# A change to a kernel

A Trainium2 kernel in raw Bass. Each change is traced through the code before it is run; then its result is given, and at the end why.

## The inputs

From the reference program:

~~~python
kernel_name = 'mk_adaln_attn_ffn_d1_seqx_r4_40bc87'
~~~

The reference program's inputs, by name, type and shape:

~~~text
x: float32 [64, 64, 1024]
cond_128: float32 [64, 128]
fside_S_0: float32 [64]
L0_cond_W0: float32 [128, 128]
L0_cond_b0: float32 [128]
L0_cond_W1: float32 [128, 128]
L0_cond_b1: float32 [128]
L0_cond_W2: float32 [128, 8]
L0_cond_b2: float32 [8]
L0_cond_weight: float32 [8, 64, 64, 1]
L0_cond_bias_k: float32 [8, 64]
L0_attn_Wq: float32 [1024, 32, 32]
L0_attn_bq: float32 [32, 32]
L0_attn_Wk: float32 [1024, 32, 1]
L0_attn_bk: float32 [32, 1]
L0_attn_Wv: float32 [1024, 32, 1]
L0_attn_bv: float32 [32, 1]
L0_cond2_weight: float32 [64, 16, 9]
L0_cond2_c_weight: float32 [64, 128]
L0_ffn_packed_weight: uint8 [512, 1024]
L0_ffn_scale: float32 []
L0_ffn_zero_point: float32 []
L0_ffn_bias: float32 [1024]
~~~

## The kernel

This version passes the check below. Parts that the changes do not touch are left out, as marked.

~~~python
import concourse.bass as bass
from concourse import mybir
from contextlib import ExitStack
F32 = mybir.dt.float32
F32R = mybir.dt.float32r
I32 = mybir.dt.int32
U8 = mybir.dt.uint8
U16 = mybir.dt.uint16
ALU = mybir.AluOpType
ACT = mybir.ActivationFunctionType
AX = mybir.AxisListType
P = 128
B, S, D = 64, 64, 1024
DH, NH = 32, 32
KE = 8
R = D // P
G, CG = 4, 16
TAPS, PAD = 9, 4
UB = 4
TU = 2
UT = UB * S
TN = UB // TU
NU = B // UB
NT = NU * TU
SLOTS = 16
SLICES = P // KE
W3 = 3 * DH
MW = P + 1
HALF = D // 2
ZLIM = 1000.0
NXT = 2
NXN = 3
NZ = 7
NP = NU + 1
AT = {}
NCOLS = 0
for _name, _n in (("cond", B), ("w0", P), ("w1", P), ("w2", KE), ("b0", 1), ("b1", 1), ("cbias", G), ("scale", 1), ("zero", 1), ("own", 4), ("b2", KE), ("mixb", P), ("brow", W3)):
    AT[_name] = slice(NCOLS, NCOLS + _n)
    NCOLS += _n
def block_program(nc, xt_in, xc_in, cols, mix_w, wq, wvk, conv_w, ctx_w, packed_t, xn_in, bias_in, out):
    ctx = ExitStack()
    with ctx:
        def sb(name, shape, dt=F32):
            return ctx.enter_context(nc.sbuf_tensor(name, shape, dt))
        def ps(name):
            return ctx.enter_context(nc.psum_tensor(name, [P, 512], F32))
        def sem(name):
            return ctx.enter_context(nc.semaphore(name))
# ... lines 49 to 52 left out
        o_c = sb("o_c", [P, 2, UB, G, DH])
        c_hi = sb("c_hi", [P, UB, G, MW], F32R)
        c_lo = sb("c_lo", [P, UB, G, MW], F32R)
        w3 = sb("w3", [P, R, W3])
        z_own = sb("z_own", [P, 3, TU, W3])
        qkv_bias = sb("qkv_bias", [P, TU, W3])
        prob = sb("prob", [P, TU, DH, DH])
        k_sb = sb("k_sb", [P, TU, DH])
        k_max = sb("k_max", [P, TU])
        k_min = sb("k_min", [P, TU])
        top2 = sb("top2", [P, TU, DH])
        den = sb("den", [P, TU, DH])
        rden = sb("rden", [P, TU, DH])
        o_sb = sb("o_sb", [P, 2, TU, DH])
        o_first = sb("o_first", [P, TU, P + 2])
        u_sb = sb("u_sb", [P, 2, UB * P])
        u_hi = sb("u_hi", [P, 2, R, UT], F32R)
        u_lo = sb("u_lo", [P, 2, R, UT], F32R)
        w_ffn = sb("w_ffn", [P, R, D], F32R)
        cw = sb("cw", [P, 2, G, P])
        cw_hi = sb("cw_hi", [P, 2, G, P], F32R)
        cw_lo = sb("cw_lo", [P, 2, G, P], F32R)
        mix_t = sb("mix_t", [P, NT, S])
        packed = sb("packed", [P, R, HALF], U8)
        low4 = sb("low4", [P, R, HALF], U8)
        ctx_sb = sb("ctx_sb", [P, G, P])
        rest_hi = sb("rest_hi", [P, P], F32R)
        rest_lo = sb("rest_lo", [P, P], F32R)
        ident = sb("ident", [P, P])
        ones = sb("ones", [P, P])
        cols_sb = sb("cols_sb", [P, NCOLS])
        cond_sb, w0_sb, w1_sb, w2_sb, b0_sb, b1_sb, cbias_sb, sc, zero, own, b2_all, mixb_all, brow_all = (
            cols_sb[:, at] for at in AT.values())
        b2_sb = b2_all[0:B, :]
        mixb_sb = mixb_all[0:KE, :]
        brow_sb = brow_all[0:NH, :]
        h_sb = sb("h_sb", [P, 2, B])
        att = sb("att", [B, 2, KE])
        att_s = sb("att_s", [B, 3])
        att_r = sb("att_r", [B, SLICES, KE])
        att_t = sb("att_t", [P, 4, B])
        mix_bias = sb("mix_bias", [P, NT])
        u_bias = sb("u_bias", [P, G, B])
        cbs = sb("cbs", [P, G])
        zp = sb("zp", [P, 5])
        zi = sb("zi", [P, 1], I32)
        flag = sb("flag", [1, 2], I32)
        bias3 = sb("bias3", [P, W3])
        wq_home = [xt[:, 1, :, :].rearrange("p r t -> p (r t)")] + [xn[:, c, :, :].rearrange("p t l -> p (t l)") for c in range(3)]
        sel = o_c[:, :, :, :, :].rearrange("p i n g d -> p (i n g d)").rearrange("p (q r c) -> p q r c", r=R, c=CG)
        z_late = low4[:, :, :].rearrange("p r q -> p (r q)").bitcast(F32)[:, 0:4 * TU * W3].rearrange("p (a t w) -> p a t w", a=4, t=TU)
        mixw = prob[:, 0, 0:8, :].rearrange("p d e -> p (d e)").rearrange("p (q i) -> p q i", i=S)
        p_f = [ps("p_f0"), ps("p_f1")]
        p_conv = [ps("p_conv0"), ps("p_conv1")]
        p_ut = [ps("p_ut0"), ps("p_ut1")]
        p_sm = [ps("p_sm0"), ps("p_sm1")]
        p_mixed = p_ut + p_f
        def qkv(a):
            return p_sm[a % 2][:, 0:TU * W3].rearrange("p (t w) -> p t w", t=TU)
        def z_ps(a):
            if a in (2, 3):
                return p_f[1][:, 0:TU * W3]
            if a in (5, 6):
                return p_sm[1][:, TU * W3:2 * TU * W3]
            return p_sm[(a + (a >= NZ)) % 2][:, TU * W3:2 * TU * W3]
        def z_sb(a):
            return z_own[:, a % NZ, :, :] if a % NZ < 3 else z_late[:, a % NZ - 3, :, :]
        def top(a):
            return p_sm[a % 2][:, TU * W3:TU * W3 + TU * DH].rearrange("p (t d) -> p t d", t=TU)
        def num(a):
            return p_sm[a % 2][:, TU * W3 + TU * DH:TU * W3 + 2 * TU * DH].rearrange("p (t d) -> p t d", t=TU)
        def o_val(k):
            if k < TU:
                return o_first[:, k, 1:P + 1].rearrange("p (d j) -> p d j", j=4)[:, :, 0]
            return o_sb[:, (k // TU) % 2, k % TU, :]
        def copies(p, g):
            return ((p_f[0], p_ut[0], p_ut[1], p_f[0]), (p_f[0], p_sm[0]) * 2)[p][g][:, 0:TN * MW].rearrange("p (n m) -> p n m", n=TN)
        def col3(a):
            return p_sm[a % 2][:, 4 * W3:5 * W3]
        o_dram = nc.dram_tensor("o_dram", [NU, UT, DH], F32).ap()
# ... lines 133 to 139 left out
        s_pk = sem("s_pk")
        s_x = [sem(f"s_xt{i}") for i in range(NXT)]
        s_xn = [sem(f"s_xn{i}") for i in range(NXN)]
        s_bias = sem("s_bias")
        s_xc = [sem(f"s_xcl{i}") for i in range(2)]
        s_out = [sem(f"s_out{i}") for i in range(NXN)]
        s_ow = sem("s_ow")
        s_oc = [sem(f"s_oc{i}") for i in range(2)]
        s_ident = sem("s_ident")
        s_ones = sem("s_ones")
        s_oz = sem("s_oz")
        s_sel = sem("s_sel")
        s_rep = sem("s_rep")
        s_cwh = sem("s_cwh")
        s_cwl = sem("s_cwl")
        s_pe0 = sem("s_pe0")
        s_act0 = sem("s_act0")
        s_att = sem("s_att")
        s_mixb = sem("s_mixb")
        s_b3 = sem("s_b3")
        s_mixed = sem("s_mixed")
        s_mixt = sem("s_mixt")
        s_w3 = sem("s_w3")
        s_col = sem("s_col")
        s_colc = sem("s_colc")
        s_zp = sem("s_zp")
        s_cbs = sem("s_cbs")
        s_flag = sem("s_flag")
        s_rest = sem("s_rest")
        s_nib = sem("s_nib")
        s_wf = sem("s_wf")
        s_wfp = sem("s_wfp")
        s_cb = sem("s_cb")
        s_ub = sem("s_ub")
        s_z = sem("s_z")
        s_zc = sem("s_zc")
        s_mix = sem("s_mix")
        s_qb = sem("s_qb")
        s_qkv = sem("s_qkv")
        s_top = sem("s_top")
        s_score = sem("s_score")
        s_sub = sem("s_sub")
        s_exp = sem("s_exp")
        s_den = sem("s_den")
        s_pv = sem("s_pv")
# ... lines 185 to 202 left out
        def unit_of(p):
            return max(p - 1, 0)
        def batches(p):
            return range(TN * p, TN * p + TN) if p < TU else range(UB)
        def added(p, g):
            return G * p + g + 1 if p <= TU else 3 * G + 3 * (G * (p - 3) + g + 1)
        def lowered(p, g):
            return G * p + g + 1 if p < TU else G * p + g - 1
        def rows_of(v, p, g):
            n = batches(p)
            return v[:, n[0]:n[-1] + 1, g, :]
        def columns(v, p):
            return v[:, 0:len(batches(p)) * P]
        def ut_view(v, p, g):
            n = batches(p)
            return v[:, unit_of(p) % 2, :, n[0] * S:n[-1] * S + S].rearrange("p r (n g c) -> p g n r c", n=len(n), g=G)[:, g, :, :, :]
        def weights(nibble, half):
            return w_ffn[:, :, 512 * half:512 * half + 512].rearrange("p r (q e) -> p r q e", e=2)[:, :, :, nibble]
        Z_SLOT = (0, 2)
        CONV_SLOT = (3, 5, 7, 9)
        UT_SLOT = (6, 8, 10, 12)
        MIX_SLOT = 6
        @block.sync
        def _(eng):
            def load_x(u):
                if u >= NXT:
                    eng.wait_ge(s_z, u - NXT + 1)
                eng.dma_start(xt[:, u % NXT, :, :], xt_in[u]).then_inc(s_x[u % NXT], 16)
            def load_n(u):
                if u >= NXN:
                    eng.wait_ge(s_out[u % NXN], 32 * (u // NXN))
                eng.dma_start(xn[:, u % NXN, :, :], xn_in[u].rearrange("t p l -> p t l")).then_inc(s_xn[u % NXN], 16)
            def load_c(u):
                if u >= 2:
                    eng.wait_ge(s_cl, lowered(u - 1, G - 1))
                eng.dma_start(xc[:, u % 2, :, :, :], xc_in[u]).then_inc(s_xc[u % 2], 16)
            def store(k):
                u, t = k // TU, k % TU
                eng.wait_ge(s_res, 2 * k + 2)
                eng.dma_start(out[u, t], xn[:, u % NXN, t, :]).then_inc(s_out[u % NXN], 16)
            def save_o(a, t):
                eng.wait_ge(s_o, TU * a + t + 1)
                eng.dma_start(o_dram[a, t * P:(t + 1) * P, :], o_sb[:, a % 2, t, :]).then_inc(s_ow, 16)
            def spread_o(a):
                eng.wait_ge(s_ow, 32 * a)
                eng.wait_ge(s_add, added(max(a - 1, 1), G - 1))
                for r in range(R if a > 1 else R // 2):
                    eng.dma_start(o_c[r * CG:(r + 1) * CG, a % 2, :, :, :].rearrange("c n g d -> c (n g) d"),
                                  o_dram[a].rearrange("(k c) d -> c k d", c=CG)).then_inc(s_oc[a % 2], 16)
            def load_wq(n, r, c, at):
                eng.dma_start(wq_home[c][:, at:at + len(r) * D], wq[:, r[0]:r[-1] + 1, :]).then_inc(s_wq[n], 16)
# ... lines 254 to 264 left out
            eng.dma_start(cw[:, :, :, :], conv_w).then_inc(s_cw, 16)
            eng.dma_start(ctx_sb[:, :, :], ctx_w).then_inc(s_ctx, 16)
            load_x(2)
            load_c(0)
# ... lines 269 to 275 left out
            for i in range(1, NU + 2):
                d = i - 2
                if 0 <= d - 1 < NU:
                    store(TU * (d - 1) + 1)
                if 2 <= i and i + 5 < NU:
                    load_x(i + 5)
                if i < NU:
                    save_o(i, 0)
                    save_o(i, 1)
                    spread_o(i)
                    if i < NU - 1:
                        load_c(i + 1)
                    if i < NXN:
                        eng.wait_ge(s_w3, 2 * i + 4)
                    load_n(i)
                if 0 <= d < NU:
                    store(TU * d)
            store(NT - 1)
            for n in range(NXN):
                eng.wait_ge(s_out[n], 32 * len(range(n, NU, NXN)))
        @block.gpsimd
        def _(eng):
            eng.memset(ident[:, :], 0.0).then_inc(s_ident, 1)
            eng.wait_ge(s_ident, 1)
            eng.affine_select(out=ident[:, :], in_=ident[:, :], compare_op=ALU.not_equal, fill=1.0,
                              base=0, pattern=[[-1, P]], channel_multiplier=1).then_inc(s_ident, 1)
            eng.memset(ones[:, :], 1.0).then_inc(s_ones, 1)
            eng.memset(o_first[:, :, :], 0.0).then_inc(s_oz, 1)
            heads = wq_home[2][:, D:2 * D].rearrange("p (d h) -> p d h", h=NH)
            eng.wait_ge(s_wq[2], 16)
            eng.tensor_tensor(heads[:, :, 0:NH // 2], heads[:, :, 0:NH // 2], heads[:, :, NH // 2:NH], ALU.add).then_inc(s_half, 1)
            eng.wait_ge(s_nib, 1)
            eng.wait_ge(s_zp, 5)
            eng.tensor_scalar(weights(0, 1), low4[:, :, 256:512], zp[:, 4:5], None, ALU.add).then_inc(s_wfp, 1)
            eng.wait_ge(s_cw, 16)
            eng.tensor_copy(cw_hi[:, :, :, :], cw[:, :, :, :]).then_inc(s_cwh, 1)
            eng.wait_ge(s_cwh, 1)
            eng.tensor_tensor(cw_lo[:, :, :, :], cw[:, :, :, :], cw_hi[:, :, :, :].bitcast(F32), ALU.subtract).then_inc(s_cwl, 1)
            def add_o(p, g):
                b = unit_of(p)
                x4 = xc[:, b % 2, :, g, 1:MW].rearrange("p n (d j) -> p n d j", j=4)
                x0 = xc[:, b % 2, :, g, 0:P].rearrange("p n (d j) -> p n d j", j=4)
                o = o_c[:, b % 2, :, g, :]
                if g == 0:
                    eng.wait_ge(s_xc[b % 2], 16 * (b // 2 + 1))
                    eng.wait_ge(s_oc[b % 2], 16 * R * ((b + 1) // 2))
                else:
                    eng.wait_ge(s_add, added(p, g - 1))
                eng.tensor_tensor(x4[:, :, :, 0:3], x4[:, :, :, 0:3], o.unsqueeze(3).broadcast_to([P, UB, DH, 3]), ALU.add).then_inc(s_add, 1)
                if p == TU:
                    return
# ... lines 327 to 329 left out
            def c_low(p, g):
                if p >= TU:
                    eng.wait_ge(s_add, added(p, min(g + 1, G - 1)))
                eng.wait_ge(s_ch, G * p + g + 1)
                if p >= TU:
                    eng.wait_ge(s_conv, G * (p - 1) + g + 1)
                eng.tensor_tensor(rows_of(c_lo, p, g), rows_of(xc[:, unit_of(p) % 2, :, :, :], p, g),
                                  rows_of(c_hi, p, g).bitcast(F32), ALU.subtract).then_inc(s_cl, 1)
            def x_bias(k):
                u = k // TU
                if k % TU == 0 and u:
                    eng.wait_ge(s_add, added(u + 1, G - 1))
                eng.wait_ge(s_xn[u % NXN], 16 * (u // NXN + 1))
                if k == 0:
                    eng.wait_ge(s_bias, 16)
                x = xn[:, u % NXN, k % TU, :]
                eng.tensor_tensor(x, x, bias_n[:, :], ALU.add).then_inc(s_xb, 1)
            def x_o(k):
                u, t = k // TU, k % TU
                eng.wait_ge(s_xb, k + 1)
                eng.wait_ge(s_o, k + 1)
                runs = xn[:, u % NXN, t, :].rearrange("p (d e) -> p d e", d=DH)
                eng.tensor_tensor(runs, runs, o_val(k).unsqueeze(2).broadcast_to([P, DH, D // DH]), ALU.add).then_inc(s_xo, 1)
            for p in range(NP):
                if p < TU:
# ... lines 355 to 357 left out
                    x_o(p)
                else:
                    add_o(p, 0)
                    add_o(p, 1)
                    if p > TU:
                        c_low(p, 0)
                    add_o(p, 2)
                    if p > TU:
                        c_low(p, 1)
                    add_o(p, 3)
                    c_low(p, 2)
                    c_low(p, 3)
                    for t in range(TU):
                        x_bias(TU * unit_of(p) + t)
                        x_o(TU * unit_of(p) + t)
        @block.scalar
        def _(eng):
            eng.dma_start(mixw, mix_w).then_inc(s_mw, 16)
            for n, bias in enumerate((b0_sb, b1_sb)):
                eng.wait_ge(s_pe0, n + 1)
                eng.activation(h_sb[:, n, :], p_sm[0][:, 64 * n:64 * n + 64], ACT.Gelu, bias=bias).then_inc(s_act0, 1)
            eng.wait_ge(s_att, 2)
            eng.activation(att[:, 1, :], att[:, 0, :], ACT.Exp, scale=-1.0, bias=att_s[:, 0:1], accum_out=att_s[:, 1:2]).then_inc(s_act0, 1)
            for j in range(4):
                eng.wait_ge(s_mixed, j + 1)
                eng.activation(mix_t[:, :, CG * j:CG * j + CG].rearrange("p t s -> p s t"),
                               p_mixed[j][:, :].rearrange("p (s t) -> p s t", t=NT), ACT.Copy).then_inc(s_mixt, 1)
            def convert_weights(half, part):
                eng.wait_ge(s_nib, half + 1)
                eng.wait_ge(s_zp, 5)
                eng.activation(weights(half, part), (low4, packed)[half][:, :, 256 * part:256 * part + 256], ACT.Identity, bias=zp[:, 4:5]).then_inc(s_wf, 1)
            def z_copy(a):
                eng.wait_ge(s_z, a + 1)
                if a >= NZ:
                    eng.wait_ge(s_mix, a - NZ + 1)
                if a == 0:
                    for t in range(TU):
                        ins = eng.activation(z_sb(0)[:, t, :], p_conv[t][:, 0:W3], ACT.Copy)
                    ins.then_inc(s_zc, 1)
                else:
                    eng.activation(z_sb(a).rearrange("p t w -> p (t w)"), z_ps(a), ACT.Copy).then_inc(s_zc, 1)
            def exp(a, t):
                eng.wait_ge(s_sub, TU * a + t + 1)
                flat = prob[:, t, :, :].rearrange("p d e -> p (d e)")
                eng.activation(flat, flat, ACT.Exp, scale=float(DH) ** -0.5).then_inc(s_exp, 1)
            def c_high(p, g):
                eng.wait_ge(s_add, added(p, g))
                if p == TU and g == 0:
                    eng.wait_ge(s_edge, 2)
                if p >= TU:
                    eng.wait_ge(s_conv, G * (p - 1) + g + 1)
                eng.activation(rows_of(c_hi, p, g), rows_of(xc[:, unit_of(p) % 2, :, :, :], p, g), ACT.Copy).then_inc(s_ch, 1)
            def u_copy(p, g):
                eng.wait_ge(s_conv, G * p + g + 1)
                if G * p + g >= 2:
                    eng.wait_ge(s_ut, G * p + g - 1)
                for i, n in enumerate(batches(p)):
                    bat = UB * unit_of(p) + n
                    ins = eng.activation(u_sb[:, g % 2, i * P:(i + 1) * P], p_conv[g % 2][:, i * P:(i + 1) * P], ACT.Identity,
                                         bias=u_bias[:, g, bat:bat + 1], scale=sc)
                ins.then_inc(s_u, 1)
            def u_high(p, g):
                eng.wait_ge(s_ut, G * p + g + 1)
                b = unit_of(p)
                if b >= 2:
                    eng.wait_ge(s_f, 4 * (b - 1))
                eng.activation(ut_view(u_hi, p, g), columns(p_ut[g % 2], p).rearrange("p (n r c) -> p n r c", n=len(batches(p)), r=R), ACT.Copy).then_inc(s_uh, 1)
            eng.wait_ge(s_ident, 2)
            eng.activation(sel[:, :, :, :], ident[:, :].rearrange("p (q c) -> p q c", c=CG).unsqueeze(2).broadcast_to([P, TN * G, R, CG]), ACT.Copy).then_inc(s_sel, 1)
            z_copy(0)
            convert_weights(0, 0)
# ... lines 429 to 470 left out
            for r in range(R // 2, R):
                eng.dma_start(o_c[r * CG:(r + 1) * CG, 1, :, :, :].rearrange("c n g d -> c (n g) d"),
                              o_dram[1].rearrange("(k c) d -> c k d", c=CG)).then_inc(s_oc[1], 16)
            exp(2, 0)
            z_copy(5)
            for p in range(TU, NP):
# ... lines 477 to 497 left out
                u_high(p, 2)
                if b > 1 and a + 1 < NU:
                    exp(a + 1, 0)
                u_high(p, 3)
# ... lines 502 to 504 left out
        def _(eng):
            eng.wait_ge(s_small, 16)
            eng.wait_ge(s_pe0, 3)
            eng.scalar_tensor_tensor(out=att[:, 0, :], in0=p_sm[0][0:B, 128:128 + KE], scalar=-1.0, in1=b2_sb, op0=ALU.mult, op1=ALU.subtract).then_inc(s_att, 1)
            eng.wait_ge(s_att, 1)
            eng.tensor_reduce(att_s[:, 0:1], att[:, 0, :], AX.X, ALU.min).then_inc(s_att, 1)
            eng.wait_ge(s_act0, 3)
            eng.reciprocal(att_s[:, 2:3], att_s[:, 1:2]).then_inc(s_att, 1)
            eng.wait_ge(s_att, 3)
            eng.tensor_scalar(att_r[:, :, :], att[:, 1, :].unsqueeze(1).broadcast_to([B, SLICES, KE]), att_s[:, 2:3], None, ALU.mult).then_inc(s_att, 1)
            eng.wait_ge(s_pe0, 4)
            eng.tensor_tensor(att_t[:, :, :], p_sm[0][:, 192:192 + B].unsqueeze(1).broadcast_to([P, 4, B]),
                              own.unsqueeze(2).broadcast_to([P, 4, B]), ALU.mult).then_inc(s_att, 1)
            def sum_heads(n, r, c, at, count=NH):
                eng.wait_ge(s_wq[n], 16)
                eng.tensor_reduce(w3[:, r[0]:r[-1] + 1, 0:DH],
                                  wq_home[c][:, at:at + len(r) * D].rearrange("p (t d h) -> p t d h", t=len(r), h=NH)[:, :, :, 0:count],
                                  AX.X, ALU.add).then_inc(s_w3, len(r))
# ... lines 523 to 549 left out
            def down(v):
                return v.unsqueeze(2).broadcast_to([P, DH, DH])
            def along(v):
                return v.unsqueeze(1).broadcast_to([P, DH, DH])
            def bias_of_qkv(a):
                if a == 0:
                    eng.wait_ge(s_col, 1)
                for t in range(TU):
                    eng.scalar_tensor_tensor(out=qkv_bias[:, t, :], in0=col3(a if a else 1), scalar=mix_bias[:, TU * a + t:TU * a + t + 1],
                                             in1=bias3[:, :], op0=ALU.mult, op1=ALU.add).then_inc(s_qb, 1)
                if a == 0:
                    eng.tensor_copy(col3(0), col3(1)).then_inc(s_colc, 1)
            def softmax_top(a):
# ... lines 563 to 565 left out
                eng.wait_ge(s_qb, TU * (a + 1))
                eng.tensor_tensor(k_sb[:, :, :], qkv(a)[:, :, 2 * DH:W3], qkv_bias[:, :, 2 * DH:W3], ALU.add).then_inc(s_qkv, 1)
                eng.tensor_tensor(qkv(a)[:, :, 0:2 * DH], qkv(a)[:, :, 0:2 * DH], qkv_bias[:, :, 0:2 * DH], ALU.add).then_inc(s_qkv, 1)
                q, k = qkv(a)[:, :, 0:DH], k_sb[:, :, :]
                eng.wait_ge(s_qkv, 2 * a + 1)
                for dst, op in ((k_max, ALU.max), (k_min, ALU.min)):
# ... lines 572 to 578 left out
            def score(a, t):
                eng.tensor_tensor(prob[:, t, :, :], down(qkv(a)[:, t, 0:DH]), along(k_sb[:, t, :]), ALU.mult).then_inc(s_score, 1)
            def subtract(a, t):
                eng.wait_ge(s_score, TU * a + t + 1)
                eng.wait_ge(s_top, 5 * a + 5)
                eng.tensor_tensor(prob[:, t, :, :], prob[:, t, :, :], down(top(a)[:, t, :]), ALU.subtract).then_inc(s_sub, 1)
            def sum_exp(a, t):
                eng.wait_ge(s_exp, TU * a + t + 1)
                eng.tensor_reduce(den[:, t, :], prob[:, t, :, :], AX.X, ALU.add).then_inc(s_den, 1)
            def times_v(a, t):
                eng.wait_ge(s_den, TU * a + t + 1)
                eng.tensor_tensor(prob[:, t, :, :], prob[:, t, :, :], along(qkv(a)[:, t, DH:2 * DH]), ALU.mult).then_inc(s_pv, 1)
            def sum_v(a, t):
                eng.wait_ge(s_pv, TU * a + t + 1)
                eng.tensor_reduce(num(a)[:, t, :], prob[:, t, :, :], AX.X, ALU.add).then_inc(s_num, 1)
# ... lines 594 to 607 left out
            def add_first(p, g):
                if p == 0 and g == 0:
                    eng.wait_ge(s_xc[0], 16)
                eng.wait_ge(s_rep, G * p + g + 1)
                x = rows_of(xc[:, 0, :, :, :], p, g)
                eng.tensor_tensor(x, copies(p, g), x, ALU.add).then_inc(s_add, 1)
            def add_edges():
                eng.wait_ge(s_xc[1], 16)
                eng.wait_ge(s_oc[1], 16 * R)
                for rows, at in ((slice(0, 64), 1), (slice(64, P), 0)):
                    x = xc[rows, 1, :, :, at:at + P].rearrange("p n g (d j) -> p n g d j", j=4)[:, :, :, :, 3 * at]
                    eng.tensor_tensor(x, x, o_c[rows, 1, :, :, :], ALU.add).then_inc(s_edge, 1)
            def c_low(p, g):
                eng.wait_ge(s_ch, G * p + g + 1)
                eng.wait_ge(s_conv, G * (p - 1) + g + 1)
                eng.tensor_tensor(rows_of(c_lo, p, g), rows_of(xc[:, unit_of(p) % 2, :, :, :], p, g),
                                  rows_of(c_hi, p, g).bitcast(F32), ALU.subtract).then_inc(s_cl1, 1)
            def u_low(p, g):
                eng.wait_ge(s_uh, G * p + g + 1)
                eng.tensor_tensor(ut_view(u_lo, p, g), columns(p_ut[g % 2], p).rearrange("p (n r c) -> p n r c", n=len(batches(p)), r=R),
                                  ut_view(u_hi, p, g).bitcast(F32), ALU.subtract).then_inc(s_ul, 1)
            def finish(k, half):
                eng.wait_ge(s_f, 2 * k + half + 1)
                if half == 0:
                    eng.wait_ge(s_xo, k + 1)
                    eng.wait_ge(s_xb, k + 1)
                x = xn[:, (k // TU) % NXN, k % TU, 512 * half:512 * half + 512]
                eng.tensor_tensor(x, p_f[half][:, :], x, ALU.add).then_inc(s_res, 1)
            def attend(a, t):
                sum_exp(a, t)
                times_v(a, t)
                sum_v(a, t)
                divide(a, t)
            def scores(a):
                softmax_top(a)
                for t in range(TU):
                    score(a, t)
                    subtract(a, t)
# ... lines 646 to 710 left out
            for i in range(3, NU + 2):
# ... lines 712 to 733 left out
                if b < NU:
                    u_low(b + 1, 2)
                    u_low(b + 1, 3)
            finish(NT - 1, 1)
        @block.tensor
        def _(eng):
            mm = eng.matmul
            def keep_busy(bank, n):
                for _ in range(n):
                    mm(bank[:, 0:P], ones[:, :], ones[:, :], start=True, stop=True)
            def project(a, t, half=None):
                if t == 0 and not half:
                    eng.wait_ge(s_x[a % NXT], 16 * (a // NXT + 1))
                    if a == 1:
                        eng.wait_ge(s_colc, 1)
                    if a in (3, 6):
                        eng.wait_ge(s_zc, a)
                    if a == 4:
                        eng.wait_ge(s_add, TU * G)
                    if a in (4, 5):
                        eng.wait_ge(s_o, TU * (a - 3))
                    if a >= NZ:
                        eng.wait_ge(s_o, TU * (a - 4))
                for r in range(R) if half is None else range(4 * half, 4 * half + 4):
                    last = mm(z_ps(a)[:, t * W3:(t + 1) * W3], xt[:, a % NXT, r, t * P:(t + 1) * P], w3[:, r, :], start=(r == 0), stop=(r == R - 1))
                if t == TU - 1 and half != 0:
                    last.then_inc(s_z, 1)
            def mix(a):
                eng.wait_ge(s_zc, a + 1 if a < 2 else 5 if a == 2 else min(a + 4, NU))
                if a >= 2:
                    eng.wait_ge(s_o, TU * (a - 1))
                for t in range(TU):
                    for h in range(2):
                        rows = slice(h * S, h * S + S)
                        last = mm(qkv(a)[rows, t, :], mix_t[rows, TU * a + t, :], z_sb(a)[rows, t, :], start=True, stop=True)
                last.then_inc(s_mix, 1)
            def conv(p, g):
                if p == 0 and g == 0:
                    eng.wait_ge(s_cwl, 1)
                if G * p + g >= 2:
                    eng.wait_ge(s_u, G * p + g - 1)
                if p == TU and g < 2:
                    eng.wait_ge(s_cl1, g + 1)
                else:
                    eng.wait_ge(s_cl, lowered(p, g))
                n = 0
                for shift in range(2):
                    for w, src in ((cw_hi, c_hi), (cw_hi, c_lo), (cw_lo, c_hi)):
                        last = mm(columns(p_conv[g % 2], p), w[:, shift, g, :], rows_of(src, p, g)[:, :, shift:shift + P], start=(n == 0), stop=(n == 5))
                        n += 1
                last.then_inc(s_conv, 1)
            def transpose_u(p, g):
                eng.wait_ge(s_u, G * p + g + 1)
                if G * p + g >= 2:
                    eng.wait_ge(s_ul, G * p + g - 1)
                else:
                    eng.wait_ge(s_add, g + 2)
                for n in range(len(batches(p))):
                    last = eng.transpose(p_ut[g % 2][:, n * P:(n + 1) * P], u_sb[:, g % 2, n * P:(n + 1) * P], ident[:, :])
                last.then_inc(s_ut, 1)
            def product(k, half, r, u, **flags):
                t = k % TU
                return mm(p_f[half][:, :], u[:, (k // TU) % 2, r, t * P:(t + 1) * P], w_ffn[:, r, 512 * half:512 * half + 512], **flags)
            def open_bank(k, half):
                if k:
                    eng.wait_ge(s_res, 2 * k + half - 1)
                elif half == 0:
                    eng.wait_ge(s_add, TU * G - 1)
                else:
                    eng.wait_ge(s_zc, 4)
                product(k, half, 0, u_hi, start=True, stop=False)
            def linear(k, slot):
                half, n = slot // 4, slot % 4
                if slot == 0:
                    if k == 0:
                        eng.wait_ge(s_wf, 2)
                        eng.wait_ge(s_rest, 2)
                    eng.wait_ge(s_ul, G * (k + 1 if k < TU else k // TU + 2))
                    open_bank(k, 0)
                for r in (2 * n, 2 * n + 1):
                    if r:
                        product(k, half, r, u_hi, start=False, stop=False)
                    if r < R - 1:
                        product(k, half, r, u_lo, start=False, stop=False)
                    else:
                        if half == 0:
                            if k == 0:
                                eng.wait_ge(s_wf, 3)
                                eng.wait_ge(s_wfp, 1)
                            open_bank(k, 1)
                            with eng.If(inexact != 0):
                                for q in range(R):
                                    for u in (u_hi, u_lo):
                                        for w in (rest_hi, rest_lo):
                                            for h in range(2):
                                                mm(p_f[h][:, :], u[:, (k // TU) % 2, q, (k % TU) * P:(k % TU) * P + P],
                                                   w[:, :].unsqueeze(1).broadcast_to([P, 4, P]), start=False, stop=False)
                        product(k, half, r, u_lo, start=False, stop=True).then_inc(s_f, 1)
            eng.wait_ge(s_small, 16)
            mm(p_sm[0][:, 0:B], w0_sb, cond_sb, start=True, stop=True).then_inc(s_pe0, 1)
            eng.wait_ge(s_act0, 1)
            mm(p_sm[0][:, B:2 * B], w1_sb, h_sb[:, 0, :], start=True, stop=True).then_inc(s_pe0, 1)
            eng.wait_ge(s_act0, 2)
            mm(p_sm[0][0:B, 128:128 + KE], h_sb[:, 1, :], w2_sb, start=True, stop=True).then_inc(s_pe0, 1)
            eng.wait_ge(s_att, 4)
            eng.wait_ge(s_ident, 2)
            eng.transpose(p_sm[0][:, 192:192 + B], att_r[:, :, :].rearrange("b q k -> b (q k)"), ident[0:B, 0:B]).then_inc(s_pe0, 1)
            eng.wait_ge(s_ones, 1)
            mm(p_sm[1][:, 0:W3], ones[0:NH, :], brow_sb, start=True, stop=True).then_inc(s_pe0, 1)
            eng.wait_ge(s_att, 5)
            eng.wait_ge(s_mw, 16)
            for n in range(4):
                for j in range(4):
                    rows = slice(32 * j, 32 * j + 32)
                    for h in range(2):
                        last = mm(p_mixed[j][h * S:h * S + S, P * n:P * n + P].rearrange("p (s t) -> p s t", s=4), mixw[rows, n, :], att_t[rows, :, h::2],
                                  start=True, stop=True)
                    if n == 3:
                        last.then_inc(s_mixed, 1)
            mm(p_sm[0][:, 256:256 + B], mixb_sb, att_t[0:KE, 0, :], start=True, stop=True).then_inc(s_pe0, 1)
            keep_busy(p_conv[0], 7)
            eng.wait_ge(s_x[0], 16)
            eng.wait_ge(s_wvk, 16)
            eng.wait_ge(s_b3, 1)
            eng.wait_ge(s_mixb, 2)
            for r in range(R):
                eng.wait_ge(s_w3, r + 1)
                last = mm(col3(1), ones[:, :], w3[:, r, :], start=(r == 0), stop=(r == R - 1))
                if r == R - 1:
                    last.then_inc(s_col, 1)
                for t in range(TU):
                    last = mm(p_conv[t][:, 0:W3], xt[:, 0, r, t * P:(t + 1) * P], w3[:, r, :], start=(r == 0), stop=(r == R - 1))
            last.then_inc(s_z, 1)
            eng.wait_ge(s_colc, 1)
            eng.wait_ge(s_mixt, 4)
            mix(0)
            project(1, 0)
            project(1, 1)
            eng.wait_ge(s_ctx, 16)
            for g in range(G):
                last = mm(p_ut[0][:, B * g:B * g + B], ctx_sb[:, g, :], cond_sb, start=True, stop=True)
            last.then_inc(s_cb, 1)
            project(2, 0)
            project(2, 1)
            mix(1)
            eng.wait_ge(s_flag, 1)
            inexact = eng.value_load(flag[0:1, 0:1], min_val=0, max_val=1)
            def copy_o(p, g):
                if g == 0:
                    eng.wait_ge(s_o, p + 1)
                    if p == 0:
                        eng.wait_ge(s_sel, 1)
                        eng.wait_ge(s_ub, G)
                if p or g == 3:
                    eng.wait_ge(s_add, 1 if p == 0 else max(G, G + g - 1))
                for n in range(TN):
                    for h in range(2):
                        last = mm(copies(p, g)[h * S:h * S + S, n, :], sel[:, n * G + g, 4 * h:4 * h + 4, :].rearrange("p r c -> p (r c)"),
                                  o_first[:, p, h:h + MW], start=True, stop=True)
                last.then_inc(s_rep, 1)
            for g in range(G):
                copy_o(0, g)
            conv(0, 0)
            conv(0, 1)
            project(3, 0, 0)
            transpose_u(0, 0)
            conv(0, 2)
            copy_o(1, 0)
            copy_o(1, 1)
            transpose_u(0, 1)
            conv(0, 3)
            transpose_u(0, 2)
            copy_o(1, 2)
            transpose_u(0, 3)
            copy_o(1, 3)
            project(3, 0, 1)
            for slot in range(SLOTS // 2):
                linear(0, slot)
                if slot < 2:
                    project(3, 1, slot)
                if slot == 1:
                    conv(1, 0)
                if slot == 2:
                    conv(1, 1)
                if slot == 3:
                    transpose_u(1, 0)
                    conv(1, 2)
                if slot == 4:
                    transpose_u(1, 1)
                    conv(1, 3)
                if slot == 5:
                    transpose_u(1, 2)
                    project(4, 0)
                if slot == 6:
                    transpose_u(1, 3)
                    project(4, 1)
            for slot in range(SLOTS // 2):
                linear(1, slot)
                if slot == 0:
                    mix(2)
            project(5, 0)
            project(5, 1)
            project(6, 0)
            conv(2, 0)
            conv(2, 1)
            transpose_u(2, 0)
            conv(2, 2)
            project(6, 1)
            transpose_u(2, 1)
            conv(2, 3)
            transpose_u(2, 2)
            mix(3)
            transpose_u(2, 3)
            for d in range(1, NU):
                conv_slot, ut_slot = ((6, 8, 10, 12), (9, 11, 13, 14)) if d == 1 else (CONV_SLOT, UT_SLOT)
                for slot in range(SLOTS):
                    linear(TU * d + slot // 8, slot % 8)
                    if d + 1 < NU:
                        if slot in ut_slot:
                            transpose_u(d + 2, ut_slot.index(slot))
                        if slot in conv_slot:
                            conv(d + 2, conv_slot.index(slot))
                    if d + 6 < NU and slot in Z_SLOT:
                        project(d + 6, Z_SLOT.index(slot))
                    if d + 3 < NU and slot == MIX_SLOT:
                        mix(d + 3)
def kernel(**inputs):
    import numpy as np
    from concourse import bacc
    from concourse.bass_utils import run_bass_kernel_spmd
    def arr(name):
        return np.asarray(inputs[name])
    x = arr("x")
    x_t = x.reshape(NU, UT, P, R).transpose(0, 2, 3, 1)
    x_pad = np.concatenate([np.zeros((B, S, PAD), np.float32), x, np.zeros((B, S, R - PAD), np.float32)], axis=2)
    x_c = x_pad.reshape(NU, UB, G, CG, MW, R).transpose(0, 5, 3, 1, 2, 4)
    taps = arr("L0_cond2_weight").reshape(G, CG, CG, TAPS).transpose(3, 2, 0, 1)
    conv_w = np.zeros((R, CG, 2, G, R, CG), np.float32)
    for r in range(R):
        for r_out in range(R):
            for k in range(2):
                if 0 <= r + R * k - r_out < TAPS:
                    conv_w[r, :, k, :, r_out, :] = taps[r + R * k - r_out]
    mixb = np.zeros((P, P), np.float32)
    mixb[0:KE] = np.tile(arr("L0_cond_bias_k"), (1, 2))
    brow = np.zeros((P, W3), np.float32)
    brow[0:NH, 0:DH] = arr("L0_attn_bq").T
    brow[0, DH:2 * DH] = arr("L0_attn_bv").reshape(DH)
    brow[0, 2 * DH:] = arr("L0_attn_bk").reshape(DH)
    mix_w = arr("L0_cond_weight").reshape(KE, 4, 4, 4, S).transpose(1, 3, 0, 2, 4).reshape(P, 4, S)
    own = (np.arange(P)[:, None] // KE % 4 == np.arange(4)).astype(np.float32)
    def rows(v):
        return np.broadcast_to(v.reshape(1, -1), (P, v.size))
    small = {"cond": arr("cond_128").T, "w0": arr("L0_cond_W0"), "w1": arr("L0_cond_W1"), "w2": arr("L0_cond_W2"),
             "b0": arr("L0_cond_b0").reshape(P, 1), "b1": arr("L0_cond_b1").reshape(P, 1),
             "cbias": np.tile(arr("fside_S_0").reshape(G, CG).T, (R, 1)),
             "scale": rows(arr("L0_ffn_scale")), "zero": rows(arr("L0_ffn_zero_point")), "own": own, "b2": rows(arr("L0_cond_b2")),
             "mixb": mixb, "brow": brow}
    ctx_w = arr("L0_cond2_c_weight").T.reshape(P, G, 1, CG)
    arrays = {
        "xt_in": x_t, "xc_in": x_c.reshape(NU, P, UB, G, MW),
        "cols": np.concatenate([small[name] for name in AT], axis=1),
        "mix_w": mix_w,
        "wq": arr("L0_attn_Wq").reshape(P, R, DH * NH),
        "wvk": np.concatenate([arr("L0_attn_Wv").reshape(P, R, DH), arr("L0_attn_Wk").reshape(P, R, DH)], axis=2),
        "conv_w": conv_w.reshape(P, 2, G, P),
        "ctx_w": np.broadcast_to(ctx_w, (P, G, R, CG)).reshape(P, G, P),
        "packed_t": arr("L0_ffn_packed_weight").T.reshape(P, R, HALF),
        "xn_in": x.reshape(NU, TU, P, D),
        "bias_in": rows(arr("L0_ffn_bias")),
    }
    nc = bacc.Bacc("TRN2", target_bir_lowering=False, num_devices=1)
    args = {}
    for name, a in arrays.items():
        arrays[name] = a = np.ascontiguousarray(a)
        args[name] = nc.dram_tensor(name + "_in", a.shape, mybir.dt.from_np(a.dtype), kind="ExternalInput").ap()
    args["out"] = nc.dram_tensor("out_0", (NU, TU, P, D), F32, kind="ExternalOutput").ap()
    block_program(nc, **args)
    r = run_bass_kernel_spmd(nc, [{name + "_in": a for name, a in arrays.items()}], core_ids=[0])
    return r.results[0]["out_0"].reshape(B, S, D)
~~~

## The check

Each version is built for the chip and then run in the instruction-level simulator with its race detector on. The run must end, and the outputs must be finite and agree with the reference within bounds. A version can fail by a data race, a semaphore race, a deadlock, NaN or inf, wrong values, a read of memory that it has not written, or a refusal by the build. The simulator fills memory that was never written with NaN and refuses most reads of bytes that still belong to an earlier tile.

## Change 1, to the kernel above

~~~diff
--- before.py
+++ after.py
@@ -72,7 +72,7 @@
         cw = sb("cw", [P, 2, G, P])
         cw_hi = sb("cw_hi", [P, 2, G, P], F32R)
         cw_lo = sb("cw_lo", [P, 2, G, P], F32R)
-        mix_t = sb("mix_t", [P, NT, S])
+        mix_t = sb("mix_t", [P, NT, 2, S])
         packed = sb("packed", [P, R, HALF], U8)
         low4 = sb("low4", [P, R, HALF], U8)
         ctx_sb = sb("ctx_sb", [P, G, P])
@@ -159,6 +159,7 @@
         s_b3 = sem("s_b3")
         s_mixed = sem("s_mixed")
         s_mixt = sem("s_mixt")
+        s_mixz = sem("s_mixz")
         s_w3 = sem("s_w3")
         s_col = sem("s_col")
         s_colc = sem("s_colc")
@@ -301,6 +302,7 @@
                               base=0, pattern=[[-1, P]], channel_multiplier=1).then_inc(s_ident, 1)
             eng.memset(ones[:, :], 1.0).then_inc(s_ones, 1)
             eng.memset(o_first[:, :, :], 0.0).then_inc(s_oz, 1)
+            eng.memset(mix_t[:, :, :, :], 0.0).then_inc(s_mixz, 1)
             heads = wq_home[2][:, D:2 * D].rearrange("p (d h) -> p d h", h=NH)
             eng.wait_ge(s_wq[2], 16)
             eng.tensor_tensor(heads[:, :, 0:NH // 2], heads[:, :, 0:NH // 2], heads[:, :, NH // 2:NH], ALU.add).then_inc(s_half, 1)
@@ -380,8 +382,12 @@
             eng.activation(att[:, 1, :], att[:, 0, :], ACT.Exp, scale=-1.0, bias=att_s[:, 0:1], accum_out=att_s[:, 1:2]).then_inc(s_act0, 1)
             for j in range(4):
                 eng.wait_ge(s_mixed, j + 1)
-                eng.activation(mix_t[:, :, CG * j:CG * j + CG].rearrange("p t s -> p s t"),
-                               p_mixed[j][:, :].rearrange("p (s t) -> p s t", t=NT), ACT.Copy).then_inc(s_mixt, 1)
+                if j == 0:
+                    eng.wait_ge(s_mixz, 1)
+                for h in range(2):
+                    rows = slice(h * S, h * S + S)
+                    eng.activation(mix_t[rows, :, h, CG * j:CG * j + CG].rearrange("p t s -> p s t"),
+                                   p_mixed[j][rows, :].rearrange("p (s t) -> p s t", t=NT), ACT.Copy).then_inc(s_mixt, 1)
             def convert_weights(half, part):
                 eng.wait_ge(s_nib, half + 1)
                 eng.wait_ge(s_zp, 5)
@@ -763,9 +769,7 @@
                 if a >= 2:
                     eng.wait_ge(s_o, TU * (a - 1))
                 for t in range(TU):
-                    for h in range(2):
-                        rows = slice(h * S, h * S + S)
-                        last = mm(qkv(a)[rows, t, :], mix_t[rows, TU * a + t, :], z_sb(a)[rows, t, :], start=True, stop=True)
+                    last = mm(qkv(a)[:, t, :], mix_t[:, TU * a + t, :, :].rearrange("p h s -> p (h s)"), z_sb(a)[:, t, :], start=True, stop=True)
                 last.then_inc(s_mix, 1)
             def conv(p, g):
                 if p == 0 and g == 0:
@@ -802,7 +806,7 @@
                 else:
                     eng.wait_ge(s_zc, 4)
                 product(k, half, 0, u_hi, start=True, stop=False)
-            def linear(k, slot):
+            def linear(k, slot, general):
                 half, n = slot // 4, slot % 4
                 if slot == 0:
                     if k == 0:
@@ -821,7 +825,7 @@
                                 eng.wait_ge(s_wf, 3)
                                 eng.wait_ge(s_wfp, 1)
                             open_bank(k, 1)
-                            with eng.If(inexact != 0):
+                            if general:
                                 for q in range(R):
                                     for u in (u_hi, u_lo):
                                         for w in (rest_hi, rest_lo):
@@ -865,7 +869,7 @@
                     last = mm(p_conv[t][:, 0:W3], xt[:, 0, r, t * P:(t + 1) * P], w3[:, r, :], start=(r == 0), stop=(r == R - 1))
             last.then_inc(s_z, 1)
             eng.wait_ge(s_colc, 1)
-            eng.wait_ge(s_mixt, 4)
+            eng.wait_ge(s_mixt, 8)
             mix(0)
             project(1, 0)
             project(1, 1)
@@ -891,72 +895,77 @@
                         last = mm(copies(p, g)[h * S:h * S + S, n, :], sel[:, n * G + g, 4 * h:4 * h + 4, :].rearrange("p r c -> p (r c)"),
                                   o_first[:, p, h:h + MW], start=True, stop=True)
                 last.then_inc(s_rep, 1)
-            for g in range(G):
-                copy_o(0, g)
-            conv(0, 0)
-            conv(0, 1)
-            project(3, 0, 0)
-            transpose_u(0, 0)
-            conv(0, 2)
-            copy_o(1, 0)
-            copy_o(1, 1)
-            transpose_u(0, 1)
-            conv(0, 3)
-            transpose_u(0, 2)
-            copy_o(1, 2)
-            transpose_u(0, 3)
-            copy_o(1, 3)
-            project(3, 0, 1)
-            for slot in range(SLOTS // 2):
-                linear(0, slot)
-                if slot < 2:
-                    project(3, 1, slot)
-                if slot == 1:
-                    conv(1, 0)
-                if slot == 2:
-                    conv(1, 1)
-                if slot == 3:
-                    transpose_u(1, 0)
-                    conv(1, 2)
-                if slot == 4:
-                    transpose_u(1, 1)
-                    conv(1, 3)
-                if slot == 5:
-                    transpose_u(1, 2)
-                    project(4, 0)
-                if slot == 6:
-                    transpose_u(1, 3)
-                    project(4, 1)
-            for slot in range(SLOTS // 2):
-                linear(1, slot)
-                if slot == 0:
-                    mix(2)
-            project(5, 0)
-            project(5, 1)
-            project(6, 0)
-            conv(2, 0)
-            conv(2, 1)
-            transpose_u(2, 0)
-            conv(2, 2)
-            project(6, 1)
-            transpose_u(2, 1)
-            conv(2, 3)
-            transpose_u(2, 2)
-            mix(3)
-            transpose_u(2, 3)
-            for d in range(1, NU):
-                conv_slot, ut_slot = ((6, 8, 10, 12), (9, 11, 13, 14)) if d == 1 else (CONV_SLOT, UT_SLOT)
-                for slot in range(SLOTS):
-                    linear(TU * d + slot // 8, slot % 8)
-                    if d + 1 < NU:
-                        if slot in ut_slot:
-                            transpose_u(d + 2, ut_slot.index(slot))
-                        if slot in conv_slot:
-                            conv(d + 2, conv_slot.index(slot))
-                    if d + 6 < NU and slot in Z_SLOT:
-                        project(d + 6, Z_SLOT.index(slot))
-                    if d + 3 < NU and slot == MIX_SLOT:
-                        mix(d + 3)
+            def units(general):
+                for g in range(G):
+                    copy_o(0, g)
+                conv(0, 0)
+                conv(0, 1)
+                project(3, 0, 0)
+                transpose_u(0, 0)
+                conv(0, 2)
+                copy_o(1, 0)
+                copy_o(1, 1)
+                transpose_u(0, 1)
+                conv(0, 3)
+                transpose_u(0, 2)
+                copy_o(1, 2)
+                transpose_u(0, 3)
+                copy_o(1, 3)
+                project(3, 0, 1)
+                for slot in range(SLOTS // 2):
+                    linear(0, slot, general)
+                    if slot < 2:
+                        project(3, 1, slot)
+                    if slot == 1:
+                        conv(1, 0)
+                    if slot == 2:
+                        conv(1, 1)
+                    if slot == 3:
+                        transpose_u(1, 0)
+                        conv(1, 2)
+                    if slot == 4:
+                        transpose_u(1, 1)
+                        conv(1, 3)
+                    if slot == 5:
+                        transpose_u(1, 2)
+                        project(4, 0)
+                    if slot == 6:
+                        transpose_u(1, 3)
+                        project(4, 1)
+                for slot in range(SLOTS // 2):
+                    linear(1, slot, general)
+                    if slot == 0:
+                        mix(2)
+                project(5, 0)
+                project(5, 1)
+                project(6, 0)
+                conv(2, 0)
+                conv(2, 1)
+                transpose_u(2, 0)
+                conv(2, 2)
+                project(6, 1)
+                transpose_u(2, 1)
+                conv(2, 3)
+                transpose_u(2, 2)
+                mix(3)
+                transpose_u(2, 3)
+                for d in range(1, NU):
+                    conv_slot, ut_slot = ((6, 8, 10, 12), (9, 11, 13, 14)) if d == 1 else (CONV_SLOT, UT_SLOT)
+                    for slot in range(SLOTS):
+                        linear(TU * d + slot // 8, slot % 8, general)
+                        if d + 1 < NU:
+                            if slot in ut_slot:
+                                transpose_u(d + 2, ut_slot.index(slot))
+                            if slot in conv_slot:
+                                conv(d + 2, conv_slot.index(slot))
+                        if d + 6 < NU and slot in Z_SLOT:
+                            project(d + 6, Z_SLOT.index(slot))
+                        if d + 3 < NU and slot == MIX_SLOT:
+                            mix(d + 3)
+            with eng.If(inexact == 0):
+                units(False)
+            with eng.If(inexact != 0):
+                units(True)
 def kernel(**inputs):
     import numpy as np
     from concourse import bacc
~~~

### Trace

1. The hunks in order.
   - `mix_t` grows from `[P, NT, S]` to `[P, NT, 2, S]`.
   - A semaphore `s_mixz` is added.
   - GpSimd gets a `memset` of `mix_t`, which increments `s_mixz`.
   - ScalarE's four copies out of `p_mixed` (banks p_ut0, p_ut1, p_f0, p_f1) become eight half-partition copies. Each increments `s_mixt`, and there is a new wait on `s_mixz` at j=0.
   - `mix(a)` issues one 128-row matmul per t instead of two 64-row ones.
   - `linear` takes `general`, and its inner `eng.If` becomes a Python `if`.
   - The wait on `s_mixt` goes from 4 to 8.
   - The whole TensorE tail moves into `units(general)`, emitted under `eng.If(inexact == 0)` and `eng.If(inexact != 0)`.

2. Space. NU=16, NT=32, so `mix_t` goes from 8192 to 16384 bytes per partition. The printed buffers with the new `mix_t`, in bytes:
   - o_c 4096, c_hi and c_lo 16512, w3 3072, z_own 2304, qkv_bias 768, prob 8192, k/top2/den/rden group 1040, o_sb 512, o_first 1040, u_sb 4096. Subtotal 41632.
   - u_hi and u_lo 32768, w_ffn 32768, the cw three 12288, mix_t 16384. Subtotal 135840.
   - packed and low4 8192, ctx_sb 2048, rest/ident/ones 2048, cols 572*4=2288, h_sb 512, att group 1612, remaining small ones 1584. Subtotal 154124.
   - The declarations of xt, xn, xc and bias_n are left out. Their uses fix shapes of 24576, 24576, 16512 and 4096, which adds 69760.
   - The total is 223884, against 229376 active bytes. The margin is 5492.

3. The Trainium skill's SBUF page gives about 208 KiB (212992) usable after the descriptor scratch. The version before the change already holds 223884-8192=215692, more than that, and it builds. So that full reserve cannot be the limit in force here. Within 224 KiB the new total fits, and padding the few odd small tensors costs hundreds of bytes, not 5 KiB. The exact limit is not settled by a printed line, so some risk stays.

4. Who writes `mix_t`? For h=0 the rows are 0:64 and the destination is `mix_t[0:64, :, 0, 16j:16j+16]`, rearranged to [64, 16, 32]. The source `p_mixed[j][0:64,:]` splits 512 as 16*32, the same shape. For h=1 the rows are 64:128 in block 1. After j=3 both diagonal blocks cover s=0..63. The off-diagonal blocks (rows 0:64 of block 1, rows 64:128 of block 0) come only from the memset, which covers all four dimensions. Every byte has a writer. Start partition 64 is legal for an ACTIVATE over 64 partitions, with SBUF output and PSUM input.

5. Is the memset ordered before the copies? GpSimd does `.then_inc(s_mixz, 1)` on completion. ScalarE waits `s_mixz >= 1` before the first copy, and later copies follow on the same in-order queue. TensorE waits `s_mixt >= 8` before `mix(0)`, so it is also after the memset through ScalarE. `s_mixz` has one incrementer and one wait. Could it cycle? Before it, GpSimd waits only on its own `s_ident`, so no.

6. The count on `s_mixt`: 4 trips times 2 gives 8, matching the wait. Both copies of j=3 must finish, so the later matmuls into p_ut[0] (context), p_f[1] (`z_ps(2)`) and `copies` cannot overlap reads of those banks. The earlier `keep_busy` uses p_conv[0]. Whether a left-out line waits on `s_mixt` is not visible. Among printed lines this is the only wait.

7. The GpSimd instruction after the memset touches `heads` in xn behind `s_wq[2]`, and the one before writes `o_first`. Neither shares bytes with `mix_t`.

8. Values of `mix`. `mix_t[:, TU*a+t, :, :]` flattened is [128, 128], with column h*64+s. The product at output partition h*64+s sums rows of half h with the coefficients, plus the other half times 0.0. The old form wrote `qkv(a)[rows]` from the same half. For a=0, t=0 index 0 is used; for a=7, index 14; for a=15, t=1, index 31, the last of 32. Could 0 times a bad z give NaN? `z_copy` writes all 128 partitions and all of W3 of each slot, and the `s_zc` wait is unchanged, so the values are finite projections.

9. PSUM. Output columns are t*96..t*96+95 of p_sm[a%2], in one bank, with start=True. The two matmuls touch disjoint columns and each completes alone, so clearing bits in the bank's quadrants loses no accumulation. The waits on `s_o` and `s_zc` ahead of them stay. `last.then_inc(s_mix, 1)` is on the t=1 matmul, which completes last in TensorE's order.

10. The branches. `inexact = eng.value_load(flag[0:1, 0:1], min_val=0, max_val=1)` stands after `s_flag >= 1` and before both Ifs. Nothing in `units` rewrites it. With 0 the first body runs and the second is skipped; with 1 the reverse. So each `s_conv`, `s_ut`, `s_f`, `s_z`, `s_mix` and `s_rep` increment occurs exactly once, and no absolute semaphore count doubles. Equality is the partner of the `!=` already used; no printed line shows it building.

11. Did any sequence change on moving? Comparing the bodies, `copy_o(0, g)`, conv(0,0) through `copy_o(1,3)`, the slots of linear 0 and 1, projects 5 and 6, and the d loop are identical; only `general` is added. All `linear` calls pass three arguments. `slot`, `g` and `d` are local to `units`, and `product` and `open_bank` are defined outside it.

12. The correction group. With general False, q/u/w matmuls are absent, as when the old If was not taken. With True, they stand after `open_bank(k, 1)` for both halves and before the stop products, while `s_rest >= 2` was waited at k=0. At half 0, n=3, r=7 the final `u_lo` product still follows with stop=True. Waits for `s_wf`, `s_wfp` and `s_res` remain unconditional inside either body, so the dropped inner If takes no wait with it.

13. Weighing. Ordering, counts, shapes and arithmetic all close. The riskiest new access is TensorE's read of the off-diagonal zeros in `mix_t`, closed by `eng.wait_ge(s_mixz, 1)` followed by `eng.wait_ge(s_mixt, 8)`. What stays open is the SBUF margin of step 3, a possible build refusal that the byte total does not support. The forecast is a pass.

Verdict before the run: it passes the check (chance of passing: 84 in 100).

### Result

The version was refused by the build.

~~~text
AssertionError: ran out of SBUF while allocating tensor att_r (dt.float32[64, 16, 8]); need 512B, have 180B (base=229164, top=229344)
  line 1020, in kernel: block_program(nc, **args)
  line 92, in block_program: att_r = sb("att_r", [B, SLICES, KE])
  line 44, in sb: return ctx.enter_context(nc.sbuf_tensor(name, shape, dt))
~~~

## Trying a fix

The message says that allocation has reached 229164 of a top of 229344, so 180 bytes remain where `att_r` needs 512. The line that set it off is `mix_t = sb("mix_t", [P, NT, 2, S])`, which adds 32*64*4 = 8192 bytes per partition. Step 2's margin was wrong, likely because left-out declarations are larger than assumed. From `att_r` through `bias3` the printed tensors need 512+1024+128+1024+16+20+4+8+384 = 3120 bytes, so at least 2940 must be freed. Narrowing `mix_t` would undo the 128-row matmul. `cw` occupies 4096 bytes and has the element layout of `u_sb`. Its last printed read increments `s_cwl`; `conv(0, 0)` waits for that, and `u_copy(0, 0)`, the first printed writer of `u_sb`, waits for `s_conv`. The two can share bytes.

~~~diff
--- before.py
+++ after.py
@@ -70,5 +70,5 @@
         u_lo = sb("u_lo", [P, 2, R, UT], F32R)
         w_ffn = sb("w_ffn", [P, R, D], F32R)
-        cw = sb("cw", [P, 2, G, P])
+        cw = u_sb[:, :, :].rearrange("p k (g m) -> p k g m", g=G)
         cw_hi = sb("cw_hi", [P, 2, G, P], F32R)
         cw_lo = sb("cw_lo", [P, 2, G, P], F32R)
~~~

Freeing 4096 bytes covers the missing 2940 and leaves 1156 for alignment. The new risk is the shared storage, but the order from `s_cwl` through `s_conv` places both reads of `cw` before any printed write of `u_sb`, and later conversions use only `cw_hi` and `cw_lo`. A left-out early use of `u_sb`, a left-out wait on `s_mixt`, or a refusal of `inexact == 0` could still show. These are less likely than a pass. Chance of passing: 82 in 100.

The patched version passed the check.

The run confirms that the space now suffices and that sharing `u_sb` passes the race detector; it was not run on a chip. The patch cures the fault for the check and gives up only separate storage for `cw`. "likely because left-out declarations are larger than assumed" was a guess at left-out lines and is false: step 2 charged `xt` for three slots instead of two, and the DMA reserve likely took the margin.

## Why change 1 failed

The deciding rule is that every buffer, together with whatever the allocator reserves, must fit below its top; the build's message shows that limit. By the printed sizes, the allocations with the smaller `mix_t` end at 224092, 5252 below the top, which is why the kernel before the change fitted; the 8192 bytes that the change adds exceed that room.

The SBUF page's 16 KiB scratch agrees with this. Printed and inferred buffers before the refused tensor come to 151004 + 61568 = 212572; adding 16384 gives 228956, 208 bytes short of the stated base. That the base contains the reserve is therefore likely, though the message does not say so.

On a chip. The build refuses this version, so no program exists and nothing reaches a chip.

The trace in hindsight. Step 2 went wrong at "xt, xn, xc and bias_n": it charged 24576 bytes for `xt`. `NXT = 2` and `xt[:, u % NXT, :, :]` give two slots of 8·256·4 = 8192, so 16384. The inferred group is 61568, not 69760, and the changed version's total is 215692, not 223884.

Step 3 then put the kernel before the change at 215692, above 212992, and concluded "that full reserve cannot be the limit in force here". The right figure is 207500, which fits. The changed version exceeds 212992 by 2700, so the margin of 5492 bytes did not exist. A check of `NXT` would have kept the SBUF page's limit standing and pointed to the refusal before the run.

Step 13 repeated the false step in saying that the byte total does not support a refusal. The refused build could not test steps 4 to 12. The patched version keeps those hunks and passes; it settles that `inexact == 0` builds, which step 10 left open. One run takes one of the two branches, so it does not execute both bodies.

To carry over. When a change takes more SBUF, add up every buffer in bytes, taking slot counts from constants such as `NXT`, and compare with the roughly 208 KiB left after the descriptor scratch. Before discarding that limit because the passing kernel seems to exceed it, recount the passing kernel.
